# A change to a kernel

A Trainium2 kernel in Tile for eight cores. Each change is traced through the code before it is run; then its result is given, and at the end why.

## The inputs

From the reference program:

~~~python
kernel_name = 'mk_seq_preln_d1_jaxref_r8_27410b'
~~~

The reference program's inputs, by name, type and shape, before any split over the cores:

~~~text
L0_attn_hidden_states: bfloat16 [4, 512, 256]
L0_attn_norm1_w: bfloat16 [256]
L0_attn_in_proj_w: bfloat16 [256, 1288]
L0_attn_conv_w: bfloat16 [768, 4]
L0_attn_conv_b: bfloat16 [768]
L0_attn_dt_bias: bfloat16 [8]
L0_attn_A_log: bfloat16 [8]
L0_attn_D_param: bfloat16 [8]
L0_attn_mixer_norm_w: bfloat16 [512]
L0_attn_out_proj_w: bfloat16 [512, 256]
L0_attn_norm2_w: bfloat16 [256]
L0_attn_gate_w: bfloat16 [256, 704]
L0_attn_up_w: bfloat16 [256, 704]
L0_attn_down_w: bfloat16 [704, 256]
L0_ffn_gate_w: bfloat16 [256, 8]
L0_ffn_w1: bfloat16 [8, 256, 896]
L0_ffn_w2: bfloat16 [8, 896, 256]
L0_ffn_w3: bfloat16 [8, 256, 896]
~~~

## The kernel

This version passes the check below.

~~~python
import concourse.bass as bass
import concourse.tile as tile
from concourse import mybir
from concourse.replica_groups import get_cc_xor_peer_info
F32 = mybir.dt.float32
BF = mybir.dt.bfloat16
I32 = mybir.dt.int32
ALU = mybir.AluOpType
ACT = mybir.ActivationFunctionType
AX = mybir.AxisListType
ENG = mybir.EngineType
NE = 8
CAP = 96
N_ARMS = 256
def input_shard_spec():
    return {"L0_attn_hidden_states": (("core_a", "core_b"), None, None)}
def kernel(tc, ins, outs):
    nc = tc.nc
    out = outs[0]
    g = {k.replace("L0_attn_", "").replace("L0_ffn_", "f_"): v for k, v in ins.items()}
    with (
        tc.sbuf_pool(name="w", bufs=1) as wp,
        tc.sbuf_pool(name="a", bufs=1) as ap_,
        tc.sbuf_pool(name="r", bufs=3) as rp,
        tc.psum_pool(name="ps", bufs=6) as pp,
        tc.psum_pool(name="pacc", bufs=1) as pa,
    ):
        def W(shape, dt, name):
            return wp.tile(shape, dt, name=name)
        def A(shape, dt, name, tag=None):
            return ap_.tile(shape, dt, name=name, tag=tag or name)
        def PS(shape=(128, 512), dt=F32):
            return pp.tile(list(shape), dt, name="ps", tag="ps")
        V, S, T, P, Q = nc.vector, nc.scalar, nc.tensor, nc.gpsimd, nc.sync
        ctx_m = tc.manual_schedule(engines={ENG.PE, ENG.Activation, ENG.DVE, ENG.Pool, ENG.SP})
        ctx_m.__enter__()
        hb = V.snap(V.partition_id() % 2)
        gath = [A([128, 7, 256], BF, f"gath{c}") for c in range(2)]
        xb = W([128, 4, 256], BF, "xb")
        Q.dma_start(out=xb[:], in_=g["hidden_states"][0].rearrange("(j p) d -> p j d", p=128))
        inw = W([128, 2, 1288], BF, "inw")
        inw_src = g["in_proj_w"].rearrange("(k p) n -> p k n", p=128)
        Q.dma_start(out=inw[:, :, 512:1288], in_=inw_src[:, :, 512:1288])
        convw = W([128, 6, 4], BF, "convw")
        S.dma_start(out=convw[:], in_=g["conv_w"].rearrange("(t p) j -> p t j", p=128))
        n1w = W([128, 2], BF, "n1w")
        S.dma_start(out=n1w[:], in_=g["norm1_w"].rearrange("(k p) -> p k", p=128))
        def bc_row(eng, name, src, n):
            t = W([128, n], BF, name)
            eng.dma_start(out=t[:], in_=src[:].unsqueeze(0).to_broadcast((128, n)))
            return t
        zero = W([128, 512], BF, "zero")
        P.memset(zero[:].bitcast(F32), 0.0)
        dtb = bc_row(Q, "dtb", g["dt_bias"], 8)
        alog = bc_row(Q, "alog", g["A_log"], 8)
        vrow = W([1, 1536], BF, "vrow")
        for lo, n, nm in ((0, 768, "conv_b"), (768, 512, "mixer_norm_w"), (1280, 256, "norm2_w")):
            Q.dma_start(out=vrow[0:1, lo:lo + n], in_=g[nm][:].unsqueeze(0))
        dbc = bc_row(Q, "dbc", g["D_param"], 8)
        S.preload_act_table_set("natural_log_exp_and_others")
        def mask(name, dt, op, cm, step, base, n=128):
            t = W([128, n], dt, name)
            P.memset(t[:], 1.0)
            P.affine_select(out=t[:], in_=t[:], compare_op=op, fill=0.0, base=base,
                            pattern=[[step, n]], channel_multiplier=cm)
            return t
        eps_sc = W([128, 2], F32, "eps")
        epsn = W([128, 2], F32, "epsn")
        flag = W([128, 2, 2], F32, "flag")
        mhalf = W([128, 1], F32, "mhalf")
        ident = mask("ident", BF, ALU.is_equal, 1, -1, 0)
        for t, i, val in ((eps_sc, 0, 1e-11 / (1.0 + 1e-6)), (eps_sc, 1, 1e-5), (epsn, 0, 512e-6), (epsn, 1, 256e-6)):
            P.memset(t[:, i:i + 1], val)
        for i in range(2):
            for j in range(2):
                P.memset(flag[:, i, j:j + 1], float(i == j))
        tri_le = mask("tri_le", BF, ALU.is_ge, -1, 1, 0)
        tri_gt = mask("tri_gt", BF, ALU.is_gt, 1, -1, 0)
        ones = W([128, 128], BF, "ones")
        P.memset(ones[:], 1.0)
        row1 = W([1, 128], BF, "row1")
        P.memset(row1[:], 1.0)
        hp = P.snap(P.partition_id() % 2)
        P.memset(mhalf[:], -0.5)
        trix = W([128, 128, 8], BF, "trix")
        sflag = A([128, 2], F32, "sflag")
        V.tensor_copy(sflag[:], flag[:, bass.ds(1 - hb, 1), :].rearrange("p a b -> p (a b)"))
        V.tensor_copy(trix[:], tri_le[:].unsqueeze(2).to_broadcast((128, 128, 8)))
        convw32 = W([128, 6, 4], F32, "convw32")
        diag = W([128, 6, 4, 128], BF, "diag")
        def mkd(eng, t, j):
            if eng is S:
                S.mul(diag[:, t, j, :], ident[:], convw32[:, t, j:j + 1])
            else:
                eng.tensor_scalar(diag[:, t, j, :], ident[:], convw32[:, t, j:j + 1], None, ALU.mult)
        P.tensor_copy(convw32[:], convw[:])
        for t in (1, 5):
            for j in range(4):
                mkd(P, t, j)
        DI = W([128, 8, 128], BF, "DI")
        dbc32 = W([128, 8], F32, "dbc32")
        P.tensor_copy(dbc32[:], dbc[:])
        def mkDI(eng, hh):
            if eng is S:
                S.mul(DI[:, hh, :], ident[:], dbc32[:, hh:hh + 1])
            else:
                eng.tensor_scalar(DI[:, hh, :], ident[:], dbc32[:, hh:hh + 1], None, ALU.mult)
        for hh in range(6):
            mkDI(P, hh)
        wg = W([128, 2, 768], BF, "wg")
        wu = W([128, 2, 640], BF, "wu")
        wd = W([128, 6, 272], BF, "wd")
        Q.dma_start(out=inw[:, :, 0:512], in_=inw_src[:, :, 0:512])
        wout0 = W([128, 4, 256], BF, "wout0")
        Q.dma_start(out=wout0[:], in_=g["out_proj_w"].rearrange("(k p) n -> p k n", p=128))
        Q.dma_start(out=wg[:, :, 0:704], in_=g["gate_w"].rearrange("(k p) n -> p k n", p=128))
        up_src = g["up_w"].rearrange("(k p) n -> p k n", p=128)
        Q.dma_start(out=wu[:], in_=up_src[:, :, 0:640])
        Q.dma_start(out=wg[:, :, 704:768], in_=up_src[:, :, 640:704])
        Q.dma_start(out=wd[:, 0:5, 0:256], in_=g["down_w"][0:640].rearrange("(k p) n -> p k n", p=128))
        Q.dma_start(out=wd[0:64, 5, 0:256], in_=g["down_w"][640:704])
        fgw = W([128, 2, 8], BF, "fgw")
        Q.dma_start(out=fgw[:], in_=g["f_gate_w"].rearrange("(k p) n -> p k n", p=128))
        w1a = W([128, NE, 2, 896], BF, "w1")
        w3a = W([128, NE, 2, 896], BF, "w3")
        w2a = W([128, NE, 7, 256], BF, "w2")
        w1, w3, w2 = ([t[:, e] for e in range(NE)] for t in (w1a, w3a, w2a))
        def load_expert(e):
            Q.dma_start(out=w1[e], in_=g["f_w1"][e].rearrange("(k p) n -> p k n", p=128))
            Q.dma_start(out=w3[e], in_=g["f_w3"][e].rearrange("(k p) n -> p k n", p=128))
            Q.dma_start(out=w2[e], in_=g["f_w2"][e].rearrange("(k p) n -> p k n", p=128))
        load_expert(0)
        s_send = A([128, 512], BF, "s_send")
        s_recv = A([128, 512], BF, "s_recv")
        osb = [A([128, 256], BF, f"osb{c}") for c in range(2)]
        diags = [(t, j) for t in (0, 2, 4) for j in range(4)]
        def mkdiag(n):
            for _ in range(min(n, len(diags))):
                mkd(V, *diags.pop(0))
        acc = [pa.tile([128, 512], F32, name=f"acc{c}") for c in range(2)]
        def warm(n, cols=256):
            for _ in range(n):
                T.matmul(acc[0][:, 0:cols], zero[:, 0:128], zero[:, 0:cols], start=True, stop=True)
        def own(c, half=hb):
            return xb[:, bass.ds(half * 2 + c, 1), :].rearrange("p a d -> p (a d)")
        with (
            tc.collective(replica_groups=[list(range(8))], shared_outs=[s_recv[:], gath[0][:], gath[1][:]], sems=3) as cc,
        ):
            st = A([128, 3, 6], F32, "st")
            mv = A([128, 3, 2], F32, "mv")
            sc = A([128, 3], F32, "sc")
            r1 = A([128, 2], F32, "r1")
            n1w32 = W([128, 2], F32, "n1w32")
            h = A([128, 3, 256], BF, "h")
            res = A([128, 2, 256], F32, "res")
            negA = A([128, 8], F32, "negA")
            warm(6, 512)
            ht = T.snap(T.partition_id() % 2)
            rt = PS([128, 4, 128], BF)
            rt2 = acc[1][:].bitcast(BF).rearrange("p (a b) -> p a b", b=128)
            xT = A([128, 2, 2, 128], BF, "xT")
            for k in range(2):
                for c in range(2):
                    T.transpose(rt[:, 2 * k + c, :], own(c, ht)[:, 128 * k:128 * k + 128], ident[:])
            warm(2, 512)
            S.copy(xT[:, 0], rt[:, 0:2, :])
            for c in range(2):
                V.bn_stats(st[:, c, :], own(c))
            for c in range(2):
                V.bn_aggr(mv[:, c, :], st[:, c, :])
            S.activation(sc[:, 0:2], mv[:, 0:2, 1], ACT.Ln, bias=eps_sc[:, 0:1])
            S.activation(sc[:, 0:2], sc[:, 0:2], ACT.Exp, scale=-0.5)
            V.bn_stats(st[:, 2, :], xb[:, 1, :])
            V.bn_aggr(mv[:, 2, :], st[:, 2, :])
            S.activation(sc[:, 2:3], mv[:, 2, 1:2], ACT.Ln, bias=eps_sc[:, 0:1])
            S.activation(sc[:, 2:3], sc[:, 2:3], ACT.Exp, scale=-0.5)
            S.activation(r1[:], mv[:, 0:2, 1], ACT.Ln, bias=eps_sc[:, 1:2])
            S.activation(r1[:], r1[:], ACT.Exp, scale=-0.5)
            S.copy(xT[:, 1], rt[:, 2:4, :])
            for c in range(2):
                V.tensor_scalar(h[:, c, :], own(c), mv[:, c, 0:1], sc[:, c:c + 1], ALU.subtract, ALU.mult)
            V.tensor_tensor(sc[:, 2:3], sc[:, 2:3], sflag[:, 0:1], ALU.mult)
            V.tensor_scalar(h[:, 2, :], xb[:, 1, :], mv[:, 2, 0:1], sc[:, 2:3], ALU.subtract, ALU.mult)
            V.tensor_scalar(n1w32[:], n1w[:], (1.0 + 1e-6) ** -0.5, None, ALU.mult)
            hTp = [PS([128, 256], BF) for _ in range(2)]
            hTq = PS([128, 2, 128], BF)
            hT = [A([128, 260], BF, f"hT{k}") for k in range(2)]
            for c in range(2):
                for k in range(2):
                    T.transpose(hTp[k][:, 128 * c:128 * c + 128], h[:, c, 128 * k:128 * k + 128], ident[:])
            V.tensor_scalar(hT[0][:, 4:260], hTp[0][:], n1w32[:, 0:1], None, ALU.mult)
            S.mul(hT[1][:, 4:260], hTp[1][:], n1w32[:, 1:2])
            for k in range(2):
                T.transpose(hTq[:, k, :], h[:, 2, 128 * k:128 * k + 128], ident[:])
            S.activation(negA[:], alog[:], ACT.Exp)
            for j in range(2):
                mkd(S, 3, j)
            dtp = PS([128, 2, 8])
            for c in range(2):
                for k in range(2):
                    T.matmul(dtp[:, c, :], hT[k][:, 4 + 128 * c:132 + 128 * c], inw[:, k, 1280:1288],
                             start=(k == 0), stop=(k == 1))
            for k in range(2):
                V.tensor_scalar(hT[k][:, 0:4], hTq[:, k, 124:128], n1w32[:, k:k + 1], None, ALU.mult)
            def bcc(t, n=2):
                return t[:].unsqueeze(1).to_broadcast((128, n, 8))
            v = A([128, 2, 8], F32, "v")
            ex = A([128, 2, 8], F32, "ex")
            wv = A([128, 2, 8], F32, "wv")
            ln = A([128, 2, 8], F32, "ln")
            tt = A([128, 2, 8], F32, "tt")
            dt = A([128, 2, 8], F32, "dt")
            dAb = A([128, 2, 8], BF, "dAb")
            xbc = A([128, 6, 260], BF, "xbc", "b3b")
            pj = {}
            def proj(t):
                pj[t] = PS([128, 260])
                for k in range(2):
                    T.matmul(pj[t][:], inw[:, k, 512 + 128 * t:640 + 128 * t], hT[k][:], start=(k == 0), stop=(k == 1))
            def evac(t, eng):
                (V.tensor_copy if eng is V else S.copy)(xbc[:, t, :], pj[t][:])
            vp = PS([128, 8])
            for k in range(4):
                T.matmul(vp[:, k:k + 1], vrow[:, 768 + 128 * k:896 + 128 * k], row1[:, 0:1], start=True, stop=True)
            for k in range(2):
                T.matmul(vp[:, 4 + k:5 + k], vrow[:, 1280 + 128 * k:1408 + 128 * k], row1[:, 0:1], start=True, stop=True)
                T.matmul(vp[:, 6 + k:7 + k], vrow[:, 512 + 128 * k:640 + 128 * k], row1[:, 0:1], start=True, stop=True)
            cb32 = W([128, 2], F32, "cb32")
            mnw32 = W([128, 4], F32, "mnw32")
            n2w32 = W([128, 2], F32, "n2w32")
            dte = A([128, 3, 8], F32, "dte")
            ta = A([128, 2, 128, 8], BF, "ta", "b4a")
            bT = A([128, 256], BF, "bT")
            cT = A([128, 256], BF, "cT")
            xs = A([128, 2, 8, 64], BF, "xs")
            sz = A([128, 4, 256], BF, "sz")
            cvp = [None, None]
            def conv_x(c, ts):
                if ts[0] == 0:
                    cvp[c] = PS([128, 512])
                p = cvp[c]
                for t in ts:
                    for j in range(4):
                        T.matmul(p[:, 128 * t:128 * t + 128], xbc[:, t, 128 * c + 1 + j:128 * c + 129 + j],
                                 diag[:, t, j, :], start=(t == 0 and j == 0), stop=False, skip_group_check=True)
                if ts[-1] == 3:
                    T.matmul(p[:], row1[:], vrow[:, 0:512], start=False, stop=True, skip_group_check=True)
                    S.activation(xs[:, c].rearrange("p a b -> p (a b)"), p[:], ACT.Silu)
            def conv_bc(t, dst):
                p = PS([128, 256])
                for j in range(4):
                    T.matmul(p[:], diag[:, t, j, :], xbc[:, t, 1 + j:257 + j], start=(j == 0), stop=(j == 3))
                S.activation(dst[:], p[:], ACT.Silu, bias=cb32[:, t - 4:t - 3])
            def gate_z(tp):
                p = PS([128, 2, 256])
                for i in range(2):
                    t = 2 * tp + i
                    for k in range(2):
                        T.matmul(p[:, i, :], inw[:, k, 128 * t:128 * t + 128], hT[k][:, 4:260], start=(k == 0), stop=(k == 1))
                S.activation(sz[:, 2 * tp:2 * tp + 2, :], p[:], ACT.Silu)
            def hbc(s):
                return s.unsqueeze(2).to_broadcast((128, 8, 64))
            def cs(c):
                return slice(128 * c, 128 * c + 128)
            for t in range(6):
                proj(t)
            V.tensor_tensor(v[:], dtp[:], bcc(dtb), ALU.add)
            mkdiag(1)
            V.scalar_tensor_tensor(tt[:], v[:], -1.0, v[:], ALU.mult, ALU.min)
            S.activation(ex[:], tt[:], ACT.Exp)
            mkdiag(3)
            evac(0, V)
            evac(1, S)
            V.tensor_scalar(wv[:], ex[:], 1.0, None, ALU.add)
            S.activation(ln[:], wv[:], ACT.Ln)
            V.scalar_tensor_tensor(tt[:], wv[:], 1.0, ex[:], ALU.subtract, ALU.subtract)
            mkdiag(1)
            V.scalar_tensor_tensor(tt[:], v[:], 0.0, tt[:], ALU.max, ALU.subtract)
            evac(3, S)
            mkdiag(1)
            V.tensor_tensor(dt[:], ln[:], tt[:], ALU.add)
            mkdiag(1)
            for j in range(2, 4):
                mkd(S, 3, j)
            for hh in range(6, 8):
                mkDI(S, hh)
            V.scalar_tensor_tensor(dAb[:], dt[:], -1.0, bcc(negA), ALU.mult, ALU.mult)
            evac(2, V)
            mkdiag(1)
            conv_x(0, (0, 1))
            conv_x(1, (0, 1))
            e23p = PS([128, 3, 16])
            T.matmul(e23p[:, 0, :], tri_gt[:], dAb[:].rearrange("p a b -> p (a b)"), start=True, stop=True)
            T.matmul(e23p[:, 1, :], ones[:], dAb[:].rearrange("p a b -> p (a b)"), start=True, stop=True)
            T.matmul(e23p[:, 2, :], tri_le[:], dAb[:].rearrange("p a b -> p (a b)"), start=True, stop=True)
            e23 = A([128, 3, 2, 8], F32, "e23")
            ecum = A([128, 8], BF, "ecum")
            S.activation(e23[:].rearrange("p a b c -> p a (b c)"), e23p[:], ACT.Exp)
            S.preload_act_table_set("silu_and_others")
            V.tensor_copy(cb32[:], vp[:, 6:8])
            V.tensor_scalar(mnw32[:], vp[:, 0:4], 512.0 ** 0.5, None, ALU.mult)
            V.tensor_scalar(n2w32[:], vp[:, 4:6], 16.0, None, ALU.mult)
            evac(4, V)
            mkdiag(4)
            conv_x(0, (2, 3))
            conv_x(1, (2, 3))
            conv_bc(4, bT)
            evac(5, V)
            V.tensor_tensor(dte[:, 0, :], dt[:, 0, :], e23[:, 0, 0, :], ALU.mult)
            V.tensor_tensor(dte[:, 2, :], dt[:, 1, :], e23[:, 0, 1, :], ALU.mult)
            V.tensor_tensor(dte[:, 1, :], dte[:, 0, :], e23[:, 1, 1, :], ALU.mult)
            btok = A([128, 2, 128], BF, "btok")
            xdec = A([128, 3, 8, 64], BF, "xdec", "b3a")
            xdt = A([128, 2, 8, 64], BF, "xdt")
            gm = A([128, 2, 128], BF, "gm")
            wout = W([128, 4, 256], BF, "wout")
            def scale_wout(k):
                V.tensor_scalar(wout[:, k, :], wout0[:, k, :], mnw32[:, k:k + 1], None, ALU.mult)
            gms = W([128, 8], F32, "gms")
            def mk_ta(c):
                V.tensor_tensor(ta[:, c], trix[:], dAb[:, c, :].unsqueeze(1).to_broadcast((128, 128, 8)), ALU.mult)
            mk_ta(0)
            gate_z(0)
            bp = PS([128, 2, 128], BF)
            for c in range(2):
                T.transpose(bp[:, c, :], bT[:, cs(c)], ident[:])
            conv_bc(5, cT)
            V.tensor_tensor(xdec[:, 1], xs[:, 0], hbc(dte[:, 1, :]), ALU.mult)
            P.tensor_copy(ecum[:], e23[:, 2, 0, :])
            P.tensor_tensor(xdt[:, 0], xs[:, 0], hbc(dt[:, 0, :]), ALU.mult)
            P.tensor_tensor(xdt[:, 1], xs[:, 1], hbc(dt[:, 1, :]), ALU.mult)
            P.tensor_tensor(xdec[:, 0], xs[:, 0], hbc(dte[:, 0, :]), ALU.mult)
            V.tensor_tensor(xdec[:, 2], xs[:, 1], hbc(dte[:, 2, :]), ALU.mult)
            V.tensor_copy(btok[:], bp[:])
            mk_ta(1)
            for k in range(3):
                scale_wout(k)
            gate_z(1)
            S.preload_act_table_set("natural_log_exp_and_others")
            sp = PS([128, 512])
            T.matmul(sp[:], btok[:, 0, :], xdec[:, 1].rearrange("p a b -> p (a b)"), start=True, stop=False)
            T.matmul(sp[:], btok[:, 1, :], xdec[:, 2].rearrange("p a b -> p (a b)"), start=False, stop=True)
            V.tensor_scalar(s_send[:], sp[:], sflag[:, 1:2], None, ALU.mult)
            gp = acc[0]
            gp_ = gp[:, 0:256].rearrange("p (c t) -> p c t", c=2)
            for k in range(2):
                T.matmul(gp[:, 256:264], ones[:], fgw[:, k, :], start=(k == 0), stop=(k == 1))
            for c in range(2):
                T.matmul(gp_[:, c, :], bT[:, cs(c)], cT[:, cs(c)], start=True, stop=True)
            V.tensor_scalar(gms[:], gp[:, 256:264], 1.0 / 256, None, ALU.mult)
            V.tensor_tensor(gm[:], gp_, tri_le[:].unsqueeze(1).to_broadcast((128, 2, 128)), ALU.mult)
            for arm in tc.SwitchCoreId([ENG.Pool], n=N_ARMS):
                peer = get_cc_xor_peer_info(arm.logical, 1, node_id_4=arm.node_id_4)
                cc.remote_dma(s_recv[:], s_send[:], remote_sem=cc.sems[0], pid=peer.peer_pid,
                              routing_id=peer.peer_routing_id, dma_engine_mask=peer.peer_dma_mask)
                cc.wait_inc(cc.sems[0], peer.peer_dma_mask.bit_count(), acquire=[s_recv[:]])
            dummy = A([128, 16], BF, "dummy")
            Q.dma_start(out=dummy[:], in_=s_recv[:, 0:16])
            for e in range(1, NE):
                load_expert(e)
            s1d = A([128, 8, 64], BF, "s1d")
            sprev = A([128, 8, 64], BF, "sprev")
            P.tensor_tensor(s1d[:], s_recv[:].rearrange("p (a b) -> p a b", b=64), hbc(e23[:, 1, 0, :]), ALU.mult)
            Lm = A([128, 2, 8, 128], BF, "Lm", "b4b")
            Ea = A([128, 2, 8, 128], BF, "Ea", "b4c")
            M = A([128, 2, 8, 128], BF, "M", "b4d")
            ce = A([128, 2, 8, 128], BF, "ce", "b4e")
            def segs(q, lhs, dst):
                c, lo = q // 2, 4 * (q % 2)
                p = PS([128, 4, 128])
                T.matmul(p[:], lhs[:], ta[:, c, :, lo:lo + 4].rearrange("p t h -> p h t"), start=True, stop=True)
                S.activation(dst[:, c, lo:lo + 4, :], p[:], ACT.Exp)
            def mul_l(c, hs=slice(0, 8)):
                V.tensor_tensor(M[:, c, hs], Lm[:, c, hs],
                                gm[:, c, :].unsqueeze(1).to_broadcast((128, hs.stop - hs.start, 128)), ALU.mult)
            def mul_c(c, hs=slice(0, 8)):
                V.tensor_tensor(ce[:, c, hs], Ea[:, c, hs],
                                cT[:, cs(c)].unsqueeze(1).to_broadcast((128, hs.stop - hs.start, 128)), ALU.mult)
            halves = (slice(0, 4), slice(4, 8))
            def y_diag(c):
                for hh in range(8):
                    T.matmul(yo(c, hh), xdt[:, c, hh, :], M[:, c, hh, :], start=False, stop=(c == 0 and hh >= 6), skip_group_check=True)
            def y_off(c):
                for hh in range(8):
                    T.matmul(yo(c, hh), sprev[:, hh, :] if c else s_recv[:, 64 * hh:64 * hh + 64], ce[:, c, hh, :],
                             start=False, stop=(c == 1 and hh >= 6), skip_group_check=True)
            gT = A([128, 4, 256], BF, "gT")
            sq = A([128, 4, 256], BF, "sq")
            h1 = A([128, 2, 256], F32, "h1")
            rr = A([128, 2], F32, "rr")
            ss2 = A([128, 2], F32, "ss2")
            rs1 = A([128, 2], F32, "rs1")
            junk = A([128, 2, 256], BF, "junk")
            xhr = A([128, 2, 272], F32, "xhr")
            h2 = A([128, 2, 256], BF, "h2")
            h2T = A([128, 2, 2, 128], BF, "h2T")
            junk2 = A([128, 2, 256], BF, "junk2")
            srr, soo, sor = (A([128, 2], F32, n) for n in ("srr", "soo", "sor"))
            def flip_h2(c):
                p = PS([128, 2, 128], BF)
                for k in range(2):
                    T.transpose(p[:, k, :], h2[:, c, 128 * k:128 * k + 128], ident[:])
                for k in range(2):
                    V.tensor_scalar(h2T[:, c, k, :], p[:, k, :], n2w32[:, k:k + 1], None, ALU.mult)
            gwf = W([128, 2, 8], F32, "gwf")
            gwh = W([128, 2, 16], BF, "gwh")
            wos = W([128, 4, 16], F32, "wos")
            woh = W([128, 4, 16], BF, "woh")
            ols = A([128, 2, 2, 16], F32, "ols")
            wgs = W([128, 6, 16], F32, "wgs")
            rrx = A([128, 2, 2], F32, "rrx")
            def split(dst, src):
                P.tensor_copy(dst[:, :, 0:8], src[:])
                P.tensor_tensor(dst[:, :, 8:16], src[:], dst[:, :, 0:8], ALU.subtract)
            aT = A([128, 2, 6, 128], BF, "aT", "b3c")
            x2 = A([128, 2, 272], F32, "x2")
            st2 = A([128, 2, 6], F32, "st2")
            mv2 = A([128, 2, 2], F32, "mv2")
            rs2 = A([128, 2], F32, "rs2")
            xn2 = A([128, 2, 256], BF, "xn2")
            m8 = A([128, 2, 8], F32, "m8")
            msk = A([128, 2, 8], BF, "msk")
            lg = A([128, 2, 8], F32, "lg")
            ve = A([128, 2], F32, "ve")
            def mlp_up(c, q):
                ps = []
                for w, n in ((wg, 3), (wu, 3 - q)):
                    p = PS([128, n, 128])
                    ps.append(p)
                    for i in range(n):
                        t = 3 * q + i
                        for k in range(2):
                            T.matmul(p[:, i, :], w[:, k, 128 * t:128 * t + 128], h2T[:, c, k, :], start=(k == 0), stop=(k == 1))
                return ps
            def mlp_act(c, q, ps):
                sg = rp.tile([128, 3, 128], BF, name="sg")
                S.activation(sg[:], ps[0][:], ACT.Silu)
                V.tensor_tensor(aT[:, c, 3 * q:2 * q + 3, :], ps[1][:], sg[:, 0:3 - q], ALU.mult)
                if q:
                    V.tensor_tensor(aT[0:64, c, 5, :], ps[0][64:128, 2, :], sg[0:64, 2, :], ALU.mult)
            def mlp_down(c):
                p = PS([128, 272])
                for t in range(6):
                    T.matmul(p[:], aT[:, c, t, :], wd[:, t, :], start=(t == 0), stop=(t == 5))
                V.tensor_tensor(x2[:, c, :], p[:], xhr[:, c, :], ALU.add)
                if c == 0:
                    V.bn_stats(st2[:, c, :], x2[:, c, 0:256])
            def lgsum(c):
                V.tensor_tensor(lg[:, c, :], x2[:, c, 256:264], x2[:, c, 264:272], ALU.add)
            def inv_std(c):
                P.tensor_tensor(rs2[:, c:c + 1], ve[:, c:c + 1], mhalf[:], ALU.pow)
            def top2(c):
                V.max(m8[:, c, :], lg[:, c, :])
            def norm3(c):
                V.tensor_scalar(xn2[:, c, :], x2[:, c, 0:256], mv2[:, c, 0:1], rs2[:, c:c + 1], ALU.subtract, ALU.mult)
            yp = [None, None]
            def yo(c, hh):
                return yp[c][64 * (hh % 2):64 * (hh % 2) + 64, hh // 2, :]
            def y_skip(c):
                yp[c] = PS([128, 4, 128])
                for hh in range(8):
                    T.matmul(yo(c, hh), xs[:, c, hh, :], DI[:, hh, :], start=(hh < 2), stop=False, skip_group_check=True)
            segs(0, tri_gt, Lm)
            segs(1, tri_gt, Lm)
            ebp = [PS([128, 4, 128]) for _ in range(2)]
            for hh in range(8):
                T.matmul(ebp[hh // 4][:, hh % 4, :], ecum[:, hh:hh + 1].to_broadcast((128, 128)), ident[:], start=True, stop=True)
            for i in range(2):
                V.tensor_tensor(ce[:, 0, 4 * i:4 * i + 4], ebp[i][:],
                                cT[:, cs(0)].unsqueeze(1).to_broadcast((128, 4, 128)), ALU.mult)
            scale_wout(3)
            flips = [(t, k) for t in range(4) for k in range(2)]
            def flip_wout(n):
                for _ in range(n):
                    t, k = flips.pop(0)
                    T.transpose(rt2[:, 4 * k + t, :], wout0[:, t, 128 * k:128 * k + 128], ident[:])
            P.tensor_scalar(res[:, 0, :], own(0, hp), mv[:, 0, 0:1], r1[:, 0:1], ALU.subtract, ALU.mult)
            P.tensor_scalar(res[:, 1, :], own(1, hp), mv[:, 1, 0:1], r1[:, 1:2], ALU.subtract, ALU.mult)
            P.tensor_tensor(gwf[:], fgw[:], gms[:].unsqueeze(1).to_broadcast((128, 2, 8)), ALU.subtract)
            split(gwh, gwf)
            P.memset(wd[64:128, 5, 0:256], 0.0)
            P.memset(aT[64:128, :, 5, :], 0.0)
            P.tensor_tensor(srr[:], r1[:], r1[:], ALU.mult)
            P.tensor_tensor(srr[:], srr[:], mv[:, 0:2, 1], ALU.mult)
            P.tensor_scalar(srr[:], srr[:], 256.0, None, ALU.mult)
            P.tensor_scalar(rrx[:, 1, :], r1[:], 1.0, None, ALU.add)
            P.memset(xhr[:, :, 264:272], 0.0)
            segs(2, tri_gt, Lm)
            segs(3, tri_gt, Lm)
            flip_wout(2)
            y_skip(0)
            segs(2, ones, Ea)
            y_skip(1)
            mul_l(0)
            segs(3, ones, Ea)
            s0p = PS([128, 512])
            T.matmul(s0p[:], btok[:, 0, :], xdec[:, 0].rearrange("p a b -> p (a b)"), start=True, stop=False)
            y_off(0)
            T.matmul(s0p[:], ident[:], s1d[:].rearrange("p a b -> p (a b)"), start=False, stop=True)
            y_diag(0)
            S.copy(sprev[:].rearrange("p a b -> p (a b)"), s0p[:])
            for hs in halves:
                mul_l(1, hs)
            y_diag(1)
            for hs in halves:
                mul_c(1, hs)
            y_off(1)
            flip_wout(3)
            V.tensor_tensor(gT[:, :, cs(0)], yp[0][:], sz[:, :, cs(0)], ALU.mult)
            S.activation(sq[:, :, cs(0)], gT[:, :, cs(0)], ACT.Square)
            V.tensor_tensor(gT[:, :, cs(1)], yp[1][:], sz[:, :, cs(1)], ALU.mult)
            V.tensor_tensor(sq[:, :, cs(1)], gT[:, :, cs(1)], gT[:, :, cs(1)], ALU.mult)
            ops = [PS([128, 256]) for _ in range(2)]
            ssp = PS([128, 2])
            for c in range(2):
                for t in range(4):
                    T.matmul(ops[c][:], gT[:, t, cs(c)], wout[:, t, :], start=(t == 0), stop=(t == 3))
                if c == 0:
                    flip_wout(3)
            for c in range(2):
                for t in range(4):
                    T.matmul(ssp[:, c:c + 1], sq[:, t, cs(c)], ones[:, 0:1], start=(t == 0), stop=(t == 3))
            rt3 = PS([128, 4, 128], BF)
            rt4 = PS([128, 8, 128], BF)
            for k in range(2):
                for t in range(6):
                    dst = rt4[:, t, :] if k == 0 else rt4[:, 6 + t, :] if t < 2 else rt3[:, t - 2, :]
                    T.transpose(dst, wd[:, t, 128 * k:128 * k + 128], ident[:])
            wdT = A([128, 12, 128], BF, "wdT")
            for c in range(2):
                S.activation(junk2[:, c, :], ops[c][:], ACT.Square, accum_out=soo[:, c:c + 1])
                V.tensor_tensor_reduce(junk[:, c, :], ops[c][:], res[:, c, :], 2.0, 0.0, ALU.mult, ALU.add, sor[:, c:c + 1])
            S.activation(rr[:], ssp[:], ACT.Ln, bias=epsn[:, 0:1])
            S.activation(rr[:], rr[:], ACT.Exp, scale=-0.5)
            woT = A([128, 8, 128], BF, "woT")
            S.copy(woT[:], rt2[:])
            P.tensor_copy(rrx[:, 0, :], rr[:])
            for c in range(2):
                V.scalar_tensor_tensor(ss2[:, c:c + 1], soo[:, c:c + 1], rr[:, c:c + 1], sor[:, c:c + 1], ALU.mult, ALU.add)
            for c in range(2):
                V.scalar_tensor_tensor(ss2[:, c:c + 1], ss2[:, c:c + 1], rr[:, c:c + 1], srr[:, c:c + 1], ALU.mult, ALU.add)
            for c in range(2):
                V.scalar_tensor_tensor(h1[:, c, :], ops[c][:], rr[:, c:c + 1], res[:, c, :], ALU.mult, ALU.add)
            S.activation(rs1[:], ss2[:], ACT.Ln, bias=epsn[:, 1:2])
            S.activation(rs1[:], rs1[:], ACT.Exp, scale=-0.5)
            S.copy(wdT[:, 0:8], rt4[:])
            S.preload_act_table_set("silu_and_others")
            warm(5)
            olp = PS([128, 2, 2, 16])
            for c in range(2):
                for k in range(2):
                    T.matmul(olp[:, 1, c, :], xT[:, k, c, :], gwh[:, k, :], start=(k == 0), stop=(k == 1))
            wop = PS([128, 4, 16])
            for t in range(4):
                for k in range(2):
                    T.matmul(wop[:, t, :], woT[:, 4 * k + t, :], gwh[:, k, :], start=(k == 0), stop=(k == 1))
            warm(3)
            for c in range(2):
                V.tensor_scalar(h2[:, c, :], h1[:, c, :], rs1[:, c:c + 1], None, ALU.mult)
                P.tensor_tensor(xhr[:, c, 0:256], h1[:, c, :], own(c, hp), ALU.add)
            for c in range(2):
                flip_h2(c)
            V.tensor_copy(wos[:], wop[:])
            P.tensor_tensor(wos[:, :, 0:8], wos[:, :, 0:8], wos[:, :, 8:16], ALU.add)
            P.tensor_tensor(wos[:, :, 0:8], wos[:, :, 0:8], mnw32[:].unsqueeze(2).to_broadcast((128, 4, 8)), ALU.mult)
            split(woh, wos[:, :, 0:8])
            V.tensor_copy(wdT[:, 8:12], rt3[:])
            u00 = mlp_up(0, 0)
            wgp = PS([128, 6, 16])
            for t in range(6):
                for k in range(2):
                    T.matmul(wgp[:, t, :], wdT[:, 6 * k + t, :], gwh[:, k, :], start=(k == 0), stop=(k == 1))
            V.tensor_copy(wgs[:], wgp[:])
            mlp_act(0, 0, u00)
            P.tensor_tensor(wgs[:, :, 0:8], wgs[:, :, 0:8], wgs[:, :, 8:16], ALU.add)
            split(wd[:, :, 256:272], wgs[:, :, 0:8])
            u01 = mlp_up(0, 1)
            for c in range(2):
                for t in range(4):
                    T.matmul(olp[:, 0, c, :], gT[:, t, cs(c)], woh[:, t, :], start=(t == 0), stop=(t == 3))
            V.tensor_copy(ols[:], olp[:])
            mlp_act(0, 1, u01)
            P.tensor_tensor(ols[:, :, :, 0:8], ols[:, :, :, 0:8], ols[:, :, :, 8:16], ALU.add)
            P.tensor_tensor(ols[:, :, :, 0:8], ols[:, :, :, 0:8], rrx[:].unsqueeze(3).to_broadcast((128, 2, 2, 8)), ALU.mult)
            P.tensor_tensor(xhr[:, :, 256:264], ols[:, 0, :, 0:8], ols[:, 1, :, 0:8], ALU.add)
            iota1 = W([128, CAP], BF, "iota1")
            iota2 = W([128, 2, 192], BF, "iota2")
            P.iota(iota2[:], pattern=[[0, 2], [1, 192]], base=65, channel_multiplier=0, allow_small_or_imprecise_dtypes=True)
            P.memset(iota2[:, 1, 0:CAP - 64], -1.0)
            P.iota(iota1[:], pattern=[[1, CAP]], base=1, channel_multiplier=0, allow_small_or_imprecise_dtypes=True)
            u10 = mlp_up(1, 0)
            mlp_act(1, 0, u10)
            u11 = mlp_up(1, 1)
            mlp_act(1, 1, u11)
            mlp_down(0)
            lgsum(0)
            mlp_down(1)
            V.bn_aggr(mv2[:, 0, :], st2[:, 0, :])
            lgsum(1)
            V.tensor_scalar(ve[:, 0:1], mv2[:, 0, 1:2], 1e-5, None, ALU.add)
            inv_std(0)
            top2(0)
            top2(1)
            V.bn_stats(st2[:, 1, :], x2[:, 1, 0:256])
            V.tensor_tensor(msk[:], lg[:], m8[:, :, 1:2].to_broadcast((128, 2, 8)), ALU.is_ge)
            V.bn_aggr(mv2[:, 1, :], st2[:, 1, :])
            V.tensor_scalar(ve[:, 1:2], mv2[:, 1, 1:2], 1e-5, None, ALU.add)
            inv_std(1)
            posp = PS([128, 3, 8])
            warm(8)
            for j, terms in enumerate((((tri_le, 0),), ((ones, 0), (tri_le, 1)), ((ones, 0), (ones, 1)))):
                for i, (lhs, c) in enumerate(terms):
                    T.matmul(posp[:, j, :], lhs[:], msk[:, c, :], start=(i == 0), stop=(i == len(terms) - 1))
            pos = A([128, 2, 8], F32, "pos")
            nmr = A([128, 1], F32, "nmr")
            V.tensor_tensor(pos[:], posp[:, 0:2, :], msk[:], ALU.mult)
            V.tensor_scalar(nmr[:], mv2[:, 0, 0:1], rs2[:, 0:1], -1.0, ALU.mult, ALU.mult)
            S.activation(xn2[:, 0, :], x2[:, 0, 0:256], ACT.Identity, bias=nmr[:], scale=rs2[:, 0:1])
            warm(6)
            G = A([128, 2, NE, CAP], BF, "G", "b3a")
            Gp = A([128, 2, NE, 64], BF, "Gp", "sz")
            Go = A([128, NE, 32], BF, "Go", "xs")
            xg = A([128, 2, NE, CAP], BF, "xg", "b3b")
            GT = A([128, 6, 2, 128], BF, "GT", "b4b")
            gate = A([128, 2, 8], F32, "gate")
            heb = [A([128, 3, 7, CAP], BF, f"he{i}", t) for i, t in enumerate(("b4a", "b4c", "b4d"))]
            he = [heb[e // 3][:, e % 3] for e in range(NE)]
            ysb = A([128, 6, 256], BF, "ys", "b4e")
            ys = [ysb[:, q, :] for q in range(6)]
            def onehot(e):
                for c, n in ((0, 64), (1, CAP)):
                    V.tensor_scalar(G[:, c, e, 0:n], iota1[:, 0:n], pos[:, c, e:e + 1], None, ALU.is_equal)
            def gated_onehot(e, eng):
                for c in range(2):
                    eng.tensor_scalar(Gp[:, c, e, :], iota1[:, 0:64], pos[:, c, e:e + 1], gate[:, c, e:e + 1], ALU.is_equal, ALU.mult)
                eng.tensor_scalar(Go[:, e, :], iota1[:, 64:96], pos[:, 1, e:e + 1], gate[:, 1, e:e + 1], ALU.is_equal, ALU.mult)
            def gather(e):
                p = PS([128, 2, CAP])
                for k in range(2):
                    for c, n in ((1, CAP), (0, 64)):
                        T.matmul(p[:, k, 0:n], xn2[:, c, 128 * k:128 * k + 128], G[:, c, e, 0:n], start=(c == 1), stop=(c == 0),
                                 skip_group_check=True)
                S.copy(xg[:, :, e, :], p[:])
            def flip(q):
                p = PS([128, 2, 128], BF)
                first = q // 4
                for c in range(first, 2):
                    src = Gp[:, c, 2 * q:2 * q + 2, :] if q < 4 else Go[:, 4 * q - 16:4 * q - 12, :]
                    T.transpose(p[:, c, :], src.rearrange("p a b -> p (a b)"), ident[:])
                S.copy(GT[:, q, first:2], p[:, first:2])
            def up(e):
                for lo, hi in ((0, 4), (4, 7)):
                    n = hi - lo
                    p1 = PS([128, n, CAP])
                    p3 = PS([128, n, CAP])
                    for p, w in ((p1, w1[e]), (p3, w3[e])):
                        for t in range(lo, hi):
                            for k in range(2):
                                T.matmul(p[:, t - lo, :], w[:, k, 128 * t:128 * t + 128], xg[:, k, e, :],
                                         start=(k == 0), stop=(k == 1))
                    s1 = rp.tile([128, 4, CAP], BF, name="s1")
                    S.activation(s1[:, 0:n, :], p1[:], ACT.Silu)
                    V.tensor_tensor(he[e][:, lo:hi, :], p3[:], s1[:, 0:n, :], ALU.mult)
            def down(q, eng=V):
                first, n, w, lo = (2 * q, 2, 64, 0) if q < 4 else (4 * q - 16, 4, 32, 64)
                p = PS([128, 256])
                for t in range(7):
                    for m in range(n):
                        T.matmul(p[w * m:w * m + w, :], he[first + m][:, t, lo:lo + w], w2[first + m][:, t, :],
                                 start=(t == 0), stop=(t == 6), skip_group_check=True)
                (S.copy if eng is S else V.tensor_copy)(ys[q], p[:])
            def combine(q, chunks=(0, 1), first=False, last=False):
                for c in chunks:
                    T.matmul(acc[c][:, 0:256], GT[:, q, c, :], ys[q], start=first, stop=last, skip_group_check=True)
            def spill():
                n = 192
                with tc.For_i(0, NE, 1) as e:
                    def at(t, *rest):
                        return t[(slice(None), bass.ds(e, 1)) + rest].rearrange("p a n -> p (a n)")
                    g1 = A([128, 2, 2, n], BF, "spill_g", "xdt")
                    for c in range(2):
                        V.tensor_scalar(g1[:, 0, c, :], iota2[:, c, :], pos[:, c, bass.ds(e, 1)], None, ALU.is_equal)
                        V.tensor_scalar(g1[:, 1, c, :], g1[:, 0, c, :], gate[:, c, bass.ds(e, 1)], None, ALU.mult)
                    p = PS([128, 2, n])
                    for k in range(2):
                        for c in range(2):
                            T.matmul(p[:, k, :], xn2[:, c, 128 * k:128 * k + 128], g1[:, 0, c, :], start=(c == 0), stop=(c == 1))
                    x_ = A([128, 2, n], BF, "spill_x", "junk3")
                    V.tensor_copy(x_[:], p[:])
                    h_ = A([128, 7, n], BF, "spill_h", "b3c")
                    for lo, hi in ((0, 2), (2, 4), (4, 6), (6, 7)):
                        p1 = PS([128, hi - lo, n])
                        p3 = PS([128, hi - lo, n])
                        for p, w in ((p1, w1a), (p3, w3a)):
                            for t in range(lo, hi):
                                for k in range(2):
                                    T.matmul(p[:, t - lo, :], at(w, k, slice(128 * t, 128 * t + 128)), x_[:, k, :],
                                             start=(k == 0), stop=(k == 1))
                        s_ = A([128, 2, n], BF, "spill_s", "res")
                        S.activation(s_[:, 0:hi - lo, :], p1[:], ACT.Silu)
                        V.tensor_tensor(h_[:, lo:hi, :], p3[:], s_[:, 0:hi - lo, :], ALU.mult)
                    y_ = A([128, 2, 256], BF, "spill_y", "h2")
                    t_ = A([128, 2, 2, 128], BF, "spill_t", "h2T")
                    m = n // 2
                    for i in range(2):
                        p = PS([128, 256])
                        for t in range(7):
                            T.matmul(p[0:m, :], h_[:, t, m * i:m * i + m], at(w2a, t, slice(0, 256)), start=(t == 0), stop=(t == 6))
                        V.tensor_copy(y_[0:m, i, :], p[0:m, :])
                        q = PS([128, 2, 128], BF)
                        for c in range(2):
                            T.transpose(q[0:m, c, :], g1[:, 1, c, m * i:m * i + m], ident[:])
                        V.tensor_copy(t_[0:m, i], q[0:m])
                    for c in range(2):
                        for i in range(2):
                            T.matmul(acc[c][:, 0:256], t_[0:m, i, c, :], y_[0:m, i, :], start=False, stop=False, skip_group_check=True)
            msum = A([128, 2], F32, "msum")
            hr = A([128, 2], F32, "hr")
            mx = A([128, 1], F32, "mx")
            ct = A([128, 8], F32, "ct")
            mxi = A([128, 1], I32, "mxi")
            onehot(0)
            norm3(1)
            gather(0)
            onehot(1)
            gather(1)
            V.tensor_tensor(msum[:], m8[:, :, 0], m8[:, :, 1], ALU.add)
            V.tensor_scalar(hr[:], rs2[:], 0.5, None, ALU.mult)
            for c in range(2):
                V.tensor_scalar(gate[:, c, :], lg[:, c, :], 2.0, msum[:, c:c + 1], ALU.mult, ALU.subtract)
            onehot(2)
            onehot(3)
            up(0)
            gather(2)
            for c in range(2):
                S.activation(gate[:, c, :], gate[:, c, :], ACT.Tanh, scale=hr[:, c:c + 1])
            V.tensor_scalar(gate[:], gate[:], 0.5, 0.5, ALU.mult, ALU.add)
            for e in range(6):
                gated_onehot(e, P)
            for arm in tc.SwitchCoreId([ENG.Pool], n=N_ARMS):
                if arm.logical % 8:
                    for c in range(2):
                        P.memset(gath[c][:].rearrange("p a b -> p (a b)").bitcast(F32), 0.0)
            up(1)
            gather(3)
            for e in range(2, 5):
                onehot(e + 2)
                up(e)
                gather(e + 2)
            onehot(7)
            V.tensor_copy(ct[:], posp[:, 1, :])
            V.scalar_tensor_tensor(ct[:], posp[:, 2, :], float(64 - CAP), ct[:], ALU.add, ALU.max)
            V.reduce_max(mx[:], ct[:], AX.X)
            V.tensor_scalar(mxi[:], mx[:], 64.0, None, ALU.is_gt)
            gated_onehot(6, V)
            gated_onehot(7, V)
            for q in (0, 1):
                down(q)
            up(5)
            gather(7)
            flip(0)
            flip(1)
            up(6)
            for q in (0, 1):
                combine(q, (0,), first=(q == 0))
            flip(2)
            up(7)
            flip(3)
            down(2)
            flip(4)
            flip(5)
            down(3)
            combine(2, (0,))
            many = nc.values_load(mxi[0:1, 0:1], engines=(ENG.PE, ENG.Activation, ENG.DVE, ENG.Pool, ENG.SP), min_val=0, max_val=1)
            combine(0, (1,), first=True)
            with tc.If(many != 0, preferred_fallthrough_block=False):
                spill()
            down(4, S)
            combine(3, (0,), last=True)
            V.tensor_tensor(osb[0][:], acc[0][:, 0:256], x2[:, 0, 0:256], ALU.add)
            down(5, S)
            for q in range(1, 6):
                combine(q, (1,), last=(q == 5))
            V.tensor_tensor(osb[1][:], acc[1][:, 0:256], x2[:, 1, 0:256], ALU.add)
            for arm in tc.SwitchCoreId([ENG.Pool], n=N_ARMS):
                rank = arm.logical % 8
                base = arm.logical - rank
                for c in range(2):
                    if rank:
                        peer = get_cc_xor_peer_info(arm.logical, rank, node_id_4=arm.node_id_4)
                        cc.remote_dma(gath[c][:, rank - 1, :], osb[c][:], remote_sem=cc.sems[1 + c],
                                      pid=peer.peer_pid, routing_id=peer.peer_routing_id, dma_engine_mask=peer.peer_dma_mask)
                    else:
                        total = sum(get_cc_xor_peer_info(base + r, r, node_id_4=arm.node_id_4).peer_dma_mask.bit_count()
                                    for r in range(1, 8))
                        cc.wait_inc(cc.sems[1 + c], total, acquire=[gath[c][:]])
        of = out[:, :, :].flatten_outer_dims().rearrange("(r c p) d -> p c r d", c=2, p=128)
        for c in range(2):
            (Q, S)[c].dma_start(out=of[:, c, 0, :], in_=osb[c][:])
            (Q, S)[c].dma_start(out=of[:, c, 1:8, :], in_=gath[c][:])
        ctx_m.__exit__(None, None, None)
~~~

## The check

Each version is built for the chip and then run in the instruction-level simulator with its race detector on. The run must end, and the outputs must be finite and agree with the reference within bounds. A version can fail by a data race, a semaphore race, a deadlock, NaN or inf, wrong values, a read of memory that it has not written, or a refusal by the build. The simulator fills memory that was never written with NaN and refuses most reads of bytes that still belong to an earlier tile. Tile gives a tile its slot at its first write; tiles of one tag take their slots in the order in which the code first writes them, while other ready work may be reordered; a deadlock over slots is found when the kernel is built.

## Change 1, to the kernel above

~~~diff
--- before.py
+++ after.py
@@ -190,6 +190,8 @@
                     T.transpose(hTp[k][:, 128 * c:128 * c + 128], h[:, c, 128 * k:128 * k + 128], ident[:])
             V.tensor_scalar(hT[0][:, 4:260], hTp[0][:], n1w32[:, 0:1], None, ALU.mult)
             S.mul(hT[1][:, 4:260], hTp[1][:], n1w32[:, 1:2])
+            for c in range(2):
+                T.matmul(acc[c][:], row1[:], vrow[:, 0:512], start=True, stop=False, skip_group_check=True)
             for k in range(2):
                 T.transpose(hTq[:, k, :], h[:, 2, 128 * k:128 * k + 128], ident[:])
             S.activation(negA[:], alog[:], ACT.Exp)
@@ -234,17 +236,13 @@
             cT = A([128, 256], BF, "cT")
             xs = A([128, 2, 8, 64], BF, "xs")
             sz = A([128, 4, 256], BF, "sz")
-            cvp = [None, None]
             def conv_x(c, ts):
-                if ts[0] == 0:
-                    cvp[c] = PS([128, 512])
-                p = cvp[c]
+                p = acc[c]
                 for t in ts:
                     for j in range(4):
                         T.matmul(p[:, 128 * t:128 * t + 128], xbc[:, t, 128 * c + 1 + j:128 * c + 129 + j],
-                                 diag[:, t, j, :], start=(t == 0 and j == 0), stop=False, skip_group_check=True)
-                if ts[-1] == 3:
-                    T.matmul(p[:], row1[:], vrow[:, 0:512], start=False, stop=True, skip_group_check=True)
+                                 diag[:, t, j, :], start=False, stop=(t == ts[-1] and j == 3), skip_group_check=True)
+                if 0 not in ts:
                     S.activation(xs[:, c].rearrange("p a b -> p (a b)"), p[:], ACT.Silu)
             def conv_bc(t, dst):
                 p = PS([128, 256])
@@ -274,19 +272,15 @@
             V.tensor_scalar(wv[:], ex[:], 1.0, None, ALU.add)
             S.activation(ln[:], wv[:], ACT.Ln)
             V.scalar_tensor_tensor(tt[:], wv[:], 1.0, ex[:], ALU.subtract, ALU.subtract)
-            mkdiag(1)
             V.scalar_tensor_tensor(tt[:], v[:], 0.0, tt[:], ALU.max, ALU.subtract)
             evac(3, S)
-            mkdiag(1)
             V.tensor_tensor(dt[:], ln[:], tt[:], ALU.add)
-            mkdiag(1)
             for j in range(2, 4):
                 mkd(S, 3, j)
-            for hh in range(6, 8):
-                mkDI(S, hh)
             V.scalar_tensor_tensor(dAb[:], dt[:], -1.0, bcc(negA), ALU.mult, ALU.mult)
             evac(2, V)
-            mkdiag(1)
+            evac(4, S)
+            mkdiag(4)
             conv_x(0, (0, 1))
             conv_x(1, (0, 1))
             e23p = PS([128, 3, 16])
@@ -297,15 +291,14 @@
             ecum = A([128, 8], BF, "ecum")
             S.activation(e23[:].rearrange("p a b c -> p a (b c)"), e23p[:], ACT.Exp)
             S.preload_act_table_set("silu_and_others")
+            mkdiag(4)
+            conv_x(0, (3, 2))
+            conv_x(1, (3, 2))
+            conv_bc(4, bT)
+            evac(5, V)
             V.tensor_copy(cb32[:], vp[:, 6:8])
             V.tensor_scalar(mnw32[:], vp[:, 0:4], 512.0 ** 0.5, None, ALU.mult)
             V.tensor_scalar(n2w32[:], vp[:, 4:6], 16.0, None, ALU.mult)
-            evac(4, V)
-            mkdiag(4)
-            conv_x(0, (2, 3))
-            conv_x(1, (2, 3))
-            conv_bc(4, bT)
-            evac(5, V)
             V.tensor_tensor(dte[:, 0, :], dt[:, 0, :], e23[:, 0, 0, :], ALU.mult)
             V.tensor_tensor(dte[:, 2, :], dt[:, 1, :], e23[:, 0, 1, :], ALU.mult)
             V.tensor_tensor(dte[:, 1, :], dte[:, 0, :], e23[:, 1, 1, :], ALU.mult)
@@ -314,8 +307,11 @@
             xdt = A([128, 2, 8, 64], BF, "xdt")
             gm = A([128, 2, 128], BF, "gm")
             wout = W([128, 4, 256], BF, "wout")
-            def scale_wout(k):
-                V.tensor_scalar(wout[:, k, :], wout0[:, k, :], mnw32[:, k:k + 1], None, ALU.mult)
+            def scale_wout(eng, k):
+                if eng is S:
+                    S.mul(wout[:, k, :], wout0[:, k, :], mnw32[:, k:k + 1])
+                else:
+                    eng.tensor_scalar(wout[:, k, :], wout0[:, k, :], mnw32[:, k:k + 1], None, ALU.mult)
             gms = W([128, 8], F32, "gms")
             def mk_ta(c):
                 V.tensor_tensor(ta[:, c], trix[:], dAb[:, c, :].unsqueeze(1).to_broadcast((128, 128, 8)), ALU.mult)
@@ -333,8 +329,10 @@
             V.tensor_tensor(xdec[:, 2], xs[:, 1], hbc(dte[:, 2, :]), ALU.mult)
             V.tensor_copy(btok[:], bp[:])
             mk_ta(1)
-            for k in range(3):
-                scale_wout(k)
+            for hh in range(6, 8):
+                mkDI(V, hh)
+            for k in range(2):
+                scale_wout(V, k)
             gate_z(1)
             S.preload_act_table_set("natural_log_exp_and_others")
             sp = PS([128, 512])
@@ -468,7 +466,6 @@
             for i in range(2):
                 V.tensor_tensor(ce[:, 0, 4 * i:4 * i + 4], ebp[i][:],
                                 cT[:, cs(0)].unsqueeze(1).to_broadcast((128, 4, 128)), ALU.mult)
-            scale_wout(3)
             flips = [(t, k) for t in range(4) for k in range(2)]
             def flip_wout(n):
                 for _ in range(n):
@@ -495,10 +492,12 @@
             segs(3, ones, Ea)
             s0p = PS([128, 512])
             T.matmul(s0p[:], btok[:, 0, :], xdec[:, 0].rearrange("p a b -> p (a b)"), start=True, stop=False)
+            T.matmul(s0p[:], ident[:], s1d[:].rearrange("p a b -> p (a b)"), start=False, stop=True)
             y_off(0)
-            T.matmul(s0p[:], ident[:], s1d[:].rearrange("p a b -> p (a b)"), start=False, stop=True)
             y_diag(0)
             S.copy(sprev[:].rearrange("p a b -> p (a b)"), s0p[:])
+            for k in range(2, 4):
+                scale_wout(S, k)
             for hs in halves:
                 mul_l(1, hs)
             y_diag(1)
~~~

### Trace

1. The diff, hunk by hunk.
 - Hunk 1: two new matmuls put `vrow[:, 0:512]` times `row1` into `acc[0]` and `acc[1]`, whole bank, `start=True, stop=False`.
 - Hunk 2: `conv_x` accumulates into `acc[c]` instead of a `ps` tile; the bias matmul at its end goes, and the activation fires when `0 not in ts`.
 - Hunk 3: three `mkdiag(1)` calls, `mkDI(S, 6..7)` and a fourth `mkdiag(1)` go; `evac(4, S)` and `mkdiag(4)` come in.
 - Hunk 4: `mkdiag(4)`, `conv_x(c, (3, 2))`, `conv_bc(4, bT)` and `evac(5, V)` move above the three reads of `vp` that fill `cb32`, `mnw32`, `n2w32`.
 - Hunk 5: `scale_wout` takes an engine.
 - Hunk 6: `mkDI(V, 6..7)` and `scale_wout(V, 0..1)`.
 - Hunks 7 and 8: `scale_wout(3)` goes; the `s1d` matmul moves ahead of `y_off(0)`; `scale_wout(S, 2..3)` follows the copy to `sprev`.

2. Hunk 1, legality. `row1` is [1,128] and `vrow[:, 0:512]` is [1,512], so K=1, M=128, N=512: fp32 output of 2048 bytes, exactly one bank. Both operands are bf16 in SBUF at partition 0. `vrow` columns 0 to 511 come from the `conv_b` DMA (256 short of 768), and `row1` from a Pool memset, both earlier in the code. This closes.

3. Could another user of `acc` clear the bias before the convolution reads it? The Trainium skill's PSUM page says a start matmul clears the written bits of the whole bank on the quadrants written, so any `start=True` in the same bank would make later additions overwrite. Writers of `acc[0]` before: `warm(6, 512)` and `warm(2, 512)`, both above hunk 1 on the same in-order engine. The next `warm` is `warm(5)` after `woT`. `gp = acc[0]` starts with `T.matmul(gp[:, 256:264], ...)` after both activations in the code, and the read of `acc[0]` by the `xs` activation orders it. `acc[1]` next sees `flip_wout` through `rt2`, later still. Nothing lies between; this closes.

4. Accumulation by hand for c=0. Bias sets bits on columns 0 to 511. `(0, 1)`: t=0, j=0..3 add to columns 0:128; t=1 to 128:256. `(3, 2)`: t=3 adds to 384:512, t=2 to 256:384, stop at t=2, j=3. The sum of bias plus four taps per column is that of the old code. The first call has `0 in ts`, so no activation; the second has none and activates once. Values agree.

5. Are the diagonals made in time? `diags` holds t=0, 2, 4, four each. First trips: `mkdiag(1)` and `mkdiag(3)` give t=0. The new `mkdiag(4)` before `conv_x(0, (0, 1))` gives t=2; the new `mkdiag(4)` before `(3, 2)` gives t=4. Total 12. t=1 and 5 are Pool's; t=3 is ScalarE's, j=0,1 early and j=2,3 still before `dAb`. `xbc` chunks: 0 V, 1 S, 3 S, 2 V, 4 S, then 5 V before `conv_bc(5, cT)`. All writes precede their reads.

6. Hunk 4, the operands of `conv_bc(4, bT)`. Its last line is `S.activation(dst[:], p[:], ACT.Silu, bias=cb32[:, t - 4:t - 3])`, so t=4 reads `cb32[:, 0:1]` as a per-partition bias. Who writes `cb32`? It is declared with `cb32 = W([128, 2], F32, "cb32")`, which writes nothing. The only writer in the file is `V.tensor_copy(cb32[:], vp[:, 6:8])`. In the old order this stands before `conv_bc(4, bT)`. In the new order the sequence is `mkdiag(4)`, `conv_x(0, (3, 2))`, `conv_x(1, (3, 2))`, `conv_bc(4, bT)`, `evac(5, V)`, and only then `V.tensor_copy(cb32[:], vp[:, 6:8])`.

7. Could dependency tracking save that read? Dependencies follow the order in which the code issues accesses. A read issued ahead of the only write gets no read-after-write edge to it; the later copy would instead have to follow the read. The pool `w` has one buffer, and `cb32` has its own name and tag, so no earlier tile under that name holds the bytes. On every schedule that keeps the code's dependencies the activation takes a bias nobody has written. A NaN bias would spread to `bT`, then `btok`, `gm` and the output. `conv_bc(5, cT)` reads `cb32[:, 1:2]` after the copy, so only t=4 is hit.

8. Does moving the `vp` reads after `evac(5, V)` also lock the `ps` slots? Tiles in order: rt, hTp0, hTp1, hTq, dtp, vp, then pj0 to pj5. With six slots, pj0 to pj4 can take the five released by rt, hTp0, hTp1, hTq and dtp, leaving vp live. pj5 needs a slot from vp or from an evacuated pj. In strict rotation it would be vp's, whose last reads now stand behind `evac(5, V)` on VectorE, which itself waits for pj5: a cycle. With a free pool, pj0's slot, released by `evac(0, V)`, serves and no cycle forms. The allocator works from a pool of free slots, so the cycle likely does not form.

9. Remaining places. `mkDI(V, 6..7)` precedes `y_skip`, which reads `DI`. `scale_wout(V, 0..1)` and `scale_wout(S, 2..3)` read `mnw32`, written well before, and precede the `ops` matmuls. `S.mul` with a [128,1] fp32 scale is the form `mkd` uses, and the ACT computation includes a per-partition scale according to the ScalarE page of the Trainium skill. Moving the `s1d` matmul ahead of `y_off(0)` keeps start then stop on `s0p`; `s1d` is produced on Pool from `s_recv` independently. These close.

10. Weighing. The fault of steps 6 and 7 holds on every schedule: the bias of the first B convolution is read before its sole write. The slot cycle of step 8 depends on the allocator and ranks second. The forecast is a failure on reading never-written memory at `cb32`, ahead of any NaN in an output.

Verdict before the run: it reads memory that it has not written, or goes out of bounds (chance of passing: 4 in 100).

### Result

The version read memory that it had not written, or went out of bounds.

~~~text
concourse.bass_interp.WorkerFailure: Worker process crashed during simulation: 1 (exit code 1), 2 (exit code 1), 3 (exit code 1), 4 (exit code 1), 5 (exit code 1), 6 (exit code 1), 7 (exit code 1), 8 (exit code 1)
Worker 1 raised RuntimeError: Attempt to read data for sbuf tensor cb32_301 (id: 63) accessed memory that's uninitialized
(The other workers' errors are in this exception's `raised`, and on stderr.)
~~~

## Trying a fix

Step 6 already names the fault. The message's `cb32_301` is the tile `cb32`, whose column 0 is the bias of `conv_bc(4, bT)`; its only write now stands below. The repair must put that one copy above the read, while the `mnw32` and `n2w32` reads keep their later place.

~~~diff
--- before.py
+++ after.py
@@ -295,7 +295,7 @@
             conv_x(0, (3, 2))
             conv_x(1, (3, 2))
+            V.tensor_copy(cb32[:], vp[:, 6:8])
             conv_bc(4, bT)
             evac(5, V)
-            V.tensor_copy(cb32[:], vp[:, 6:8])
             V.tensor_scalar(mnw32[:], vp[:, 0:4], 512.0 ** 0.5, None, ALU.mult)
             V.tensor_scalar(n2w32[:], vp[:, 4:6], 16.0, None, ALU.mult)
~~~

The `vp` matmuls stand far above, so the copy fills both columns of `cb32` before either `conv_bc` reads one. No tile is added and the order of first writes in `ps` stays; the failing version already got past slot allocation, and `vp` keeps its later last reads. What remains is a fault the crash hid, in the shared `acc` banks or the moved `s1d` matmul; both trace clean, so a pass is likely. Chance of passing: 91 in 100.

The patched version passed the check.

The run confirms that the one moved copy cures the fault in simulation; the patched version was not run on a chip. It adds no more order than `conv_bc(4, bT)` needs and gives up only the place of the `cb32` copy behind `evac(5, V)`. The `mnw32` and `n2w32` scalings keep theirs. The other hunks passed together, and none was tested alone. The printed code shows no other place to mend.

## Why change 1 failed

The deciding rule is the check's own: an activation's read of its bias from memory that was never written is refused. Tile draws dependencies from the order in which the code issues accesses, so a write issued later cannot supply an earlier read. Before the change, the copy stood ahead of both `conv_bc` calls and protected them.

A chip would be harmed, though not run: with no edge from the copy to the read, the B convolution would add whatever SBUF holds instead of the `conv_b` values, and `bT` feeds `btok` and the `gp` products.

The trace in hindsight. The forecast was right. Steps 6 and 7 decided it and hold.

The doubt left open in step 8, a slot cycle through `vp` and `pj[5]`, is settled for both versions. The simulator started on the failing version, so the build found no deadlock. The patched version still has its last reads of `vp`, the `mnw32` and `n2w32` scalings, behind `evac(5, V)`, and it passed. Step 8 rested partly on how the allocator picks a free slot, which the code does not print.

The spread of NaN in step 7 stays untested, because the read itself was refused first.

To carry over. When a change moves a call earlier, look inside the called function for every tile it reads, such as a bias operand, and check that the writes which supply each read still come before the new place in the code.
